# A change to a kernel

A Trainium2 kernel in raw Bass for eight cores. Each change is traced through the code before it is run; then its result is given, and at the end why.

## The inputs

From the reference program:

~~~python
kernel_name = 'mk_seq_postln_d1_jaxref_4096_3df94e'
def setup_inputs(seed: int = 0):
    np.random.seed(seed)
    _w = jnp.asarray
    def _L0_attn_setup():
        import jax, jax.numpy as jnp
        import numpy as np
        import math
        NUM_HEADS = 32
        HEAD_DIM = 128
        HIDDEN = NUM_HEADS * HEAD_DIM
        BATCH = 2
        SEQ = 2048
        def _alibi_slopes(n_heads):
            closest_pow2 = 2 ** math.floor(math.log2(n_heads))
            base = 2.0 ** (-2.0 ** (-(math.log2(closest_pow2) - 3)))
            slopes = [base ** i for i in range(1, closest_pow2 + 1)]
            if closest_pow2 != n_heads:
                extra_base = 2.0 ** (-2.0 ** (-(math.log2(2 * closest_pow2) - 3)))
                n_extra = min(closest_pow2, n_heads - closest_pow2)
                slopes += [extra_base ** i for i in range(1, 2 * n_extra + 1, 2)]
            return jnp.asarray(slopes, dtype=jnp.float32)
        key = jax.random.key(seed)
        k1, k2, k3, k4 = jax.random.split(key, 4)
        hidden_states = jax.random.normal(k1, (BATCH, SEQ, HIDDEN), dtype=jnp.float32)
        Wq = jax.random.normal(k2, (HIDDEN, HIDDEN), dtype=jnp.float32) * 0.02
        Wkv = jax.random.normal(k3, (HIDDEN, 2 * HEAD_DIM), dtype=jnp.float32) * 0.02
        Wo = jax.random.normal(k4, (HIDDEN, HIDDEN), dtype=jnp.float32) * 0.02
        return {'hidden_states': hidden_states, 'Wq': Wq, 'Wkv': Wkv, 'Wo': Wo}
    _L0_attn_in = _L0_attn_setup()
    def _L0_ffn_setup():
        import jax, jax.numpy as jnp
        import numpy as np
        H = 4096
        I = 11008
        B, S = (2, 2048)
        key = jax.random.key(seed)
        k1, k2, k3 = jax.random.split(key, 3)
        x = jax.random.normal(k1, (B, S, H), dtype=jnp.float32)
        w_gate_up = jax.random.normal(k2, (2 * I, H), dtype=jnp.float32) * 0.02
        w_down = jax.random.normal(k3, (H, I), dtype=jnp.float32) * 0.02
        return {'x': x, 'w_gate_up': w_gate_up, 'w_down': w_down}
    _L0_ffn_in = _L0_ffn_setup()
    _d = {
        "L0_attn_hidden_states": _L0_attn_in["hidden_states"],
        "L0_attn_Wq": _L0_attn_in["Wq"],
        "L0_attn_Wkv": _L0_attn_in["Wkv"],
        "L0_attn_Wo": _L0_attn_in["Wo"],
        "L0_ffn_w_gate_up": _L0_ffn_in["w_gate_up"],
        "L0_ffn_w_down": _L0_ffn_in["w_down"],
    }
    _x0 = _d["L0_attn_hidden_states"]
    _d["L0_attn_hidden_states"] = jax.random.normal(jax.random.fold_in(jax.random.key(seed), 1), (4, 2048, 4096), dtype=_x0.dtype)
    del _x0
    return _d
~~~

## The kernel

This version passes the check below. Parts that the changes do not touch are left out, as marked.

~~~python
import math
import numpy as np
import ml_dtypes
import concourse.bass as bass
import concourse.mybir as mybir
from concourse.bass_utils import run_bass_kernel_spmd
F32 = mybir.dt.float32
BF16 = mybir.dt.bfloat16
AF = mybir.ActivationFunctionType
ALU = mybir.AluOpType
B, S, H, NH, HD = 4, 2048, 4096, 32, 128
IC = H // 128
NT = S // 128
II = 11008
NJ = II // 128
EPS = 1e-5
SCALE = HD ** -0.5
NEG = -1.0e30
NCORES = 8
NTOK = 1024
NHC = 8
NBO = 8
NBD = (NJ + 3) // 4
NRES = 30
def _alibi_slopes(n_heads):
    closest_pow2 = 2 ** math.floor(math.log2(n_heads))
    base = 2.0 ** (-(2.0 ** (-(math.log2(closest_pow2) - 3))))
    slopes = [base ** i for i in range(1, closest_pow2 + 1)]
    if closest_pow2 != n_heads:
        extra_base = 2.0 ** (-(2.0 ** (-(math.log2(2 * closest_pow2) - 3))))
        n_extra = min(closest_pow2, n_heads - closest_pow2)
        slopes += [extra_base ** i for i in range(1, 2 * n_extra + 1, 2)]
    return slopes
PERM = [15 - s // 2 if s % 2 == 0 else s // 2 for s in range(NT)]
SLOPES32 = np.asarray(_alibi_slopes(NH), dtype=np.float32)
CONST_VALS = [SCALE, -1.0, 1.0, 0.0, EPS, -0.5]
_NC_CACHE = [None]
def build_program():
    nc = bass.Bass("TRN2", target_bir_lowering=False)
    XO = nc.dram_tensor("XO", [128, IC, NTOK], F32, kind="ExternalInput").ap()
    XZ = nc.dram_tensor("XZ", [2, 128, IC, 512], F32, kind="ExternalInput").ap()
    QW = nc.dram_tensor("QW", [NH, 128, IC, 128], F32, kind="ExternalInput").ap()
    KVW = nc.dram_tensor("KVW", [128, IC, 256], F32, kind="ExternalInput").ap()
    XON = nc.dram_tensor("XON", [8, 128, H], F32, kind="ExternalInput").ap()
    OW = nc.dram_tensor("OW", [NHC, 128, NH, 512], F32, kind="ExternalInput").ap()
    GATE = nc.dram_tensor("GATE", [NJ, 128, IC, 128], F32, kind="ExternalInput").ap()
    UPW = nc.dram_tensor("UPW", [NJ, 128, IC, 128], F32, kind="ExternalInput").ap()
    DWT = nc.dram_tensor("DWT", [NHC, 128, NJ, 512], F32, kind="ExternalInput").ap()
    BPAIR = nc.dram_tensor("BPAIR", [16, 128, S], F32, kind="ExternalInput").ap()
    IDENT = nc.dram_tensor("IDENT", [128, 128], BF16, kind="ExternalInput").ap()
    CONSTS = nc.dram_tensor("CONSTS", [128, len(CONST_VALS)], F32,
                            kind="ExternalInput").ap()
    xa_sp = nc.dram_tensor("xa_sp", [8, 128, H], F32, kind="Internal").ap()
    y_sp = nc.dram_tensor("y_sp", [8, 128, H], F32, kind="Internal").ap()
    h_sp = nc.dram_tensor("h_sp", [NJ, 128, NTOK], BF16, kind="Internal").ap()
    attn_sp = nc.dram_tensor("attn_sp", [NH // 2, 128, S], BF16,
                             kind="Internal").ap()
    OUT = nc.dram_tensor("OUT", [8, 128, H], F32, kind="ExternalOutput").ap()
    ident = nc.alloc_sbuf_tensor("ident", [128, 128], BF16)
    consts = nc.alloc_sbuf_tensor("consts", [128, len(CONST_VALS)], F32)
    for ci, cv in enumerate(CONST_VALS):
        nc.const_aps.register(F32, cv, consts[:, ci:ci + 1])
    def sems(name, n):
        return [nc.alloc_semaphore("s_%s%d" % (name, i)) for i in range(n)]
    s_w0, s_xp, s_qw, s_xz = sems("w0", 4), sems("xp", 16), sems("qw", 3), sems("xz", 8)
    s_bp, s_asp = sems("bp", 2), sems("asp", 2)
    s_qmm, s_qe = nc.alloc_semaphore("s_qmm"), nc.alloc_semaphore("s_qe")
    s_cst, s_kvo = nc.alloc_semaphore("s_cst"), nc.alloc_semaphore("s_kvo")
    s_kv, s_kve = nc.alloc_semaphore("s_kv"), nc.alloc_semaphore("s_kve")
    s_vt, s_vte = nc.alloc_semaphore("s_vt"), nc.alloc_semaphore("s_vte")
    s_ska, s_skb = nc.alloc_semaphore("s_ska"), nc.alloc_semaphore("s_skb")
    s_qk, s_exp = nc.alloc_semaphore("s_qk"), nc.alloc_semaphore("s_exp")
    s_ri = nc.alloc_semaphore("s_ri")
    s_tl, s_tle = nc.alloc_semaphore("s_tl"), nc.alloc_semaphore("s_tle")
    s_th, s_the = nc.alloc_semaphore("s_th"), nc.alloc_semaphore("s_the")
    s_at, s_ot = nc.alloc_semaphore("s_at"), nc.alloc_semaphore("s_ot")
    s_pv, s_ae = nc.alloc_semaphore("s_pv"), nc.alloc_semaphore("s_ae")
    s_atl, s_ow, s_xl = sems("atl", 7), sems("ow", 8), sems("xl", 4)
    s_x67, s_xr = nc.alloc_semaphore("s_x67"), nc.alloc_semaphore("s_xr")
    s_oa = nc.alloc_semaphore("s_oa")
    s_bb = nc.alloc_semaphore("s_bb")
    s_xaA, s_xaB = nc.alloc_semaphore("s_xaA"), nc.alloc_semaphore("s_xaB")
    s_spA, s_spB = nc.alloc_semaphore("s_spA"), nc.alloc_semaphore("s_spB")
    s_sp67, s_ln = nc.alloc_semaphore("s_sp67"), nc.alloc_semaphore("s_ln")
    s_gu, s_hs = sems("gu", 3), sems("hs", 2)
    s_xt, s_xca = nc.alloc_semaphore("s_xt"), nc.alloc_semaphore("s_xca")
    s_xcd = nc.alloc_semaphore("s_xcd")
    s_ff, s_si = nc.alloc_semaphore("s_ff"), nc.alloc_semaphore("s_si")
    s_hd = nc.alloc_semaphore("s_hd")
    s_hr, s_wd, s_yr = sems("hr", 7), sems("wd", 4), sems("yr", 8)
    s_ys, s_yl = sems("ys", 8), sems("yl", 8)
    s_db, s_ya = nc.alloc_semaphore("s_db"), nc.alloc_semaphore("s_ya")
    s_y = nc.alloc_semaphore("s_y")
    s_va, s_rs = nc.alloc_semaphore("s_va"), nc.alloc_semaphore("s_rs")
    s_bs = nc.alloc_semaphore("s_bs")
    s_mv, s_out = nc.alloc_semaphore("s_mv"), nc.alloc_semaphore("s_out")
    s_f1, s_f2 = nc.alloc_semaphore("s_f1"), nc.alloc_semaphore("s_f2")
    NPRE = 5
    QB = 3
    QS = 4
    NFIL = (NH - NPRE) * 2 * IC
    NUN = 256
    def fill_to(u):
        if u >= 228:
            return NFIL
        goal = int(round(NFIL / 228.0 * u))
        if u % 16 >= 12:
            goal = max(goal, (2 * (u // 16 + 2) - NPRE) * 2 * IC)
        return min(goal, NFIL)
    q_lo, q_hi = [0] * NUN, [0] * NUN
    pos = 0
    for u in range(NUN):
        q_lo[u] = pos
        pos = max(pos, min(fill_to(u + 1), (pos // IC + 1) * IC))
        q_hi[u] = pos
    q_done = [range(q_lo[u] // IC, q_hi[u] // IC) for u in range(NUN)]
    width = [128 * (PERM[u % 16] + 1) for u in range(NUN)]
    wide = [w > 1024 for w in width]
    hi_half = [False] * NUN
    n_wide = [0] * NUN
    ska_lo, ska_hi, skb_hi = [0] * NUN, [0] * NUN, [0] * NUN
    a_ska = b_ska = b_skb = cnt = 0
    a_unit = b_unit = -1
    for u in range(NUN):
        if wide[u]:
            cnt += 1
# ... lines 127 to 129 left out
        elif a_unit <= b_unit:
            ska_lo[u] = a_ska
            a_ska, a_unit = u + 1, u
        else:
            hi_half[u] = True
            ska_hi[u], skb_hi[u] = b_ska, b_skb
            b_ska, b_skb, b_unit = u + 1, 0, u
        n_wide[u] = cnt
    qw_cnt = [(i - 2) // QB + 1 for i in range(NH)]
    AB = 64 * 1024
    A0 = 16896
    def at(name, shape, dt, off):
        return nc.alloc_sbuf_tensor_at(name, shape, dt, offset=A0 + off)
# ... lines 143 to 148 left out
    QP = at("QP", [128, QS, NT, 128], BF16, 28672 + AB + QB * 8192)
    Z0 = 28672 + AB + QB * 8192 + QS * 4096
    xz0 = at("xz0", [128, IC, 512], BF16, Z0)
    xz1 = at("xz1", [128, IC, 512], BF16, Z0 + 32768)
    bp = at("bp", [128, 2, S], F32, Z0)
    attnP = at("attnP", [128, 2, 16, 128], BF16, Z0 + 16384)
    ptr = at("ptr", [128, 4, S], BF16, 12288)
    sbs = at("sbs", [128, 3, S], F32, Z0 + 32768)
# ... lines 157 to 185 left out
    YOFF = [0, 114688, 16384, 32768, 49152, 65536, 135168, 151552]
    YJ = [7, 21, 31, 39, 47, 55, 69, 77]
# ... lines 188 to 193 left out
    def yx(i):
        return yxa[:, i] if i < 6 else yxb[:, i - 6]
    def hview(j):
        if j < 14:
            return hres0[:, j]
        if j < 24:
            return hres1[:, j - 14]
        if j < 30:
            return hres2[:, j - 24]
        if j < 62:
            return hres3[:, j - 30]
        return hres4[:, j - 62]
    def xa_chunk(i, hc):
        if i < 4:
            return xaA[:, i, 512 * hc:512 * hc + 512]
        if i == 4:
            return xa4[:, 512 * hc:512 * hc + 512]
        if i == 5 and hc < 6:
            return xa5a[:, 512 * hc:512 * hc + 512]
        if i == 5:
            return xa5b[:, 512 * hc - 3072:512 * hc - 2560]
        return st67[:, i - 6]
    JOBS = ([(0, 0, 1), (1, 0, 1), (2, 0, 1), (0, 1, 2), (1, 1, 2), (2, 1, 2)]
            + [(j, 0, 2) for j in range(3, NJ)])
    NJOB = len(JOBS)
    def job_banks(k):
        if k < 6:
            b = (2 * k) % 8
            return b, b + 1
        b = 4 * (JOBS[k][0] % 2)
        return b, b + 2
    def job_free(k):
        if k < 4:
            return 0
        if k < 6:
            return k - 3
        return (4, 6)[k - 6] if k < 8 else k - 1
    xz = [xz0, xz1]
    pbuf = [pb01[:, 0], pb01[:, 1], pb23[:, 0], pb23[:, 1]]
    attnV = attnT.ap().rearrange("p z h s (r two) -> p z h (s r) two", two=2)
    Kf = Ksb.ap().rearrange("p t r -> p (t r)")
    with (
        nc.psum_tensor("ps", [128, 8 * 512], F32) as ps,
        nc.Block() as blk,
    ):
        def bank(b, n=1):
            return ps[:, b * 512:(b + n) * 512]
        vtp = ps[:, 0:2 * 512].bitcast(BF16)
        tpl = ps[:, 4 * 512:5 * 512].bitcast(BF16)
        tph = ps[:, 5 * 512:6 * 512].bitcast(BF16)
        at_b = bank(6)
        def attn_dst(g):
            c = g % 4
            if g < 56:
                return attnP[:, g // 4 % 2, 4 * c:4 * c + 4, :]
            return attnT[:, c // 2, g // 4, 4 * (c % 2):4 * (c % 2) + 4, :]
        def xt_bank(c):
            b = c % 4 if c < 16 else 6 + c % 2
            return ps[:, 512 * b:512 * b + 512].bitcast(BF16)
        def xt_dst(c):
            i, q = c // 4, c % 4
            return x2T[:, i // 4, 8 * q:8 * q + 8,
                       128 * (i % 4):128 * (i % 4) + 128]
        def qhead_evac(e, src, qh):
            i, half = qh // 2, qh % 2
            p = i // 2
            dst = QP[:, p % QS, 8 * half:8 * half + 8, :].rearrange(
                "p s (r two) -> p s r two", two=2)[:, :, :, i % 2]
            return dst, src.rearrange("p (s r) -> p s r", r=64)
        @blk.gpsimd
        def _(e):
            for g in range(4):
                c = slice(8 * g, 8 * g + 8)
                e.dma_start(kvw[:, c, :], KVW[:, c, :]).then_inc(s_w0[g], 16)
                e.dma_start(qwb[:, 0, c, :], QW[0][:, c, :]).then_inc(s_w0[g], 16)
                e.dma_start(qwb[:, 1, c, :], QW[1][:, c, :]).then_inc(s_w0[g], 16)
                for i in range(4 * g, 4 * g + 4):
                    e.dma_start(xown[:, 2 * i:2 * i + 2, :],
                                XO[:, 2 * i:2 * i + 2, :]).then_inc(s_xp[i], 16)
            e.dma_start(qwb[:, 2], QW[2]).then_inc(s_qw[2], 16)
            e.wait_ge(s_qmm, 2)
            e.dma_start(qwb[:, 0], QW[3]).then_inc(s_qw[0], 16)
            for g in range(4):
                c = slice(8 * g, 8 * g + 8)
                e.dma_start(xz0[:, c, :], XZ[0][:, c, :]).then_inc(s_xz[g], 16)
            e.wait_ge(s_qmm, 4)
            e.dma_start(qwb[:, 1], QW[4]).then_inc(s_qw[1], 16)
            for g in range(4):
                c = slice(8 * g, 8 * g + 8)
                e.dma_start(xz1[:, c, :], XZ[1][:, c, :]).then_inc(s_xz[4 + g], 16)
            for i in range(5, NH):
                e.wait_ge(s_qmm, 2 * (i - 3) + 2)
                e.dma_start(qwb[:, i % QB], QW[i]).then_inc(s_qw[i % QB], 16)
            e.wait_ge(s_qmm, 2 * NH)
            e.wait_ge(s_qk, 16 * 14)
            for n in range(NHC * NBO):
                if n >= NBO:
                    e.wait_ge(s_bb, n - NBO + 1)
                e.dma_start(owb[:, n % NBO],
                            OW[n // NBO][:, 4 * (n % NBO):4 * (n % NBO) + 4, :]
                            ).then_inc(s_ow[n % NBO], 16)
            e.wait_ge(s_spA, 16 * NHC)
            for j in range(NJ):
                if j < 3:
                    e.wait_ge(s_ln, 2 * (j + 1))
                else:
                    e.wait_ge(s_ff, j + 1)
                e.dma_start(gub[:, j % 3, 0], GATE[j]).then_inc(s_gu[j % 3], 16)
                e.dma_start(gub[:, j % 3, 1], UPW[j]).then_inc(s_gu[j % 3], 16)
            for g in range(NHC * NBD):
                hc, k = g // NBD, g % NBD
                j0, j1 = 4 * k, min(NJ, 4 * k + 4)
                if g >= 4:
                    e.wait_ge(s_db, g - 3)
                e.dma_start(wdb[:, g % 4, 0:j1 - j0, :],
                            DWT[hc][:, j0:j1, :]).then_inc(s_wd[g % 4], 16)
        @blk.sync
        def _(e):
            e.dma_start(ident[:], IDENT).then_inc(s_cst, 16)
            e.dma_start(consts[:], CONSTS).then_inc(s_cst, 16)
            e.wait_ge(s_kv, 1)
            e.dma_start(bp[:, 0], BPAIR[0]).then_inc(s_bp[0], 16)
            e.dma_start(bp[:, 1], BPAIR[1]).then_inc(s_bp[1], 16)
            for p in range(16):
                if p < 14:
                    e.wait_ge(s_ska, 16 * (p + 1))
                    e.dma_start(bp[:, p % 2], BPAIR[p + 2]).then_inc(
                        s_bp[p % 2], 16)
                    e.wait_ge(s_at, 4 * (p + 1))
                    e.dma_start(attn_sp[p], attnP[:, p % 2]).then_inc(
                        s_asp[p % 2], 16)
            e.wait_ge(s_qmm, 2 * NH)
            for i in range(14):
                e.wait_ge(s_asp[i % 2], 16 * (i // 2 + 1))
                e.dma_start(attnT[:, :, i].rearrange("p z s r -> p z (s r)"),
                            attn_sp[i].rearrange("p (z c) -> p z c", z=2)
                            ).then_inc(s_atl[i // 2], 16)
            e.wait_ge(s_pv, NUN)
            e.wait_ge(s_at, 64)
            for i in range(4):
                e.dma_start(xaA[:, i, 0:1024], XON[i][:, 0:1024]).then_inc(
                    s_xl[0], 16)
            e.dma_start(xa4[:, 0:1024], XON[4][:, 0:1024]).then_inc(s_xl[1], 16)
            e.dma_start(xa5a[:, 0:1024], XON[5][:, 0:1024]).then_inc(s_xl[1], 16)
            e.dma_start(st67[:], XON[6:8, :, 0:512].rearrange("i p c -> p i c")
                        ).then_inc(s_x67, 16)
            for i in range(4):
                e.dma_start(xaA[:, i, 1024:H], XON[i][:, 1024:H]).then_inc(
                    s_xl[2], 16)
            e.dma_start(xa4[:, 1024:H], XON[4][:, 1024:H]).then_inc(s_xl[3], 16)
            e.dma_start(xa5a[:, 1024:3072], XON[5][:, 1024:3072]).then_inc(
                s_xl[3], 16)
            e.dma_start(xa5b[:], XON[5][:, 3072:H]).then_inc(s_xl[3], 16)
            for hc in range(1, NHC):
                e.wait_ge(s_sp67, 16 * hc)
# ... lines 349 to 360 left out
            for i in range(7):
                dst = (hres3[:, 8 * i:8 * i + 8] if i < 4
                       else hres4[:, 8 * i - 32:8 * i - 24])
                e.dma_start(dst, h_sp[NRES + 8 * i:NRES + 8 * i + 8].rearrange(
                    "j p n -> p j n")).then_inc(s_hr[i], 16)
            for hc in range(NHC):
# ... lines 367 to 382 left out
        def _(e):
            for ic in range(IC):
# ... lines 385 to 389 left out
                for sg in range(2):
                    mm = e.matmul(bank(sg), kvw[:, ic, 0:128],
                                  xown[:, ic, sg * 512:(sg + 1) * 512],
                                  start=st, stop=sp)
                for sg in range(2):
                    mm = e.matmul(bank(2 + sg), kvw[:, ic, 128:256],
                                  xown[:, ic, sg * 512:(sg + 1) * 512],
                                  start=st, stop=sp)
                if sp:
                    mm.then_inc(s_kvo, 1)
                for h in range(2):
                    for sg in range(2):
                        mm = e.matmul(bank(4 + 2 * h + sg), qwb[:, h, ic, :],
                                      xown[:, ic, sg * 512:(sg + 1) * 512],
                                      start=st, stop=sp)
                        if sp:
                            mm.then_inc(s_qmm, 1)
            def q_pre(i):
                e.wait_ge(s_qw[i % QB], 16 * qw_cnt[i])
                b0 = 4 if i % 2 == 0 else 6
                e.wait_ge(s_qe, 2 * (i - 2) + 2)
                for sg in range(2):
                    for ic in range(IC):
                        mm = e.matmul(bank(b0 + sg), qwb[:, i % QB, ic, :],
                                      xown[:, ic, sg * 512:(sg + 1) * 512],
                                      start=ic == 0, stop=ic == IC - 1)
                    mm.then_inc(s_qmm, 1)
            def kv_other(z):
                e.wait_ge(s_kve, 16 if z == 0 else 32)
                for ic in range(IC):
                    if ic % 8 == 0:
                        e.wait_ge(s_xz[4 * z + ic // 8], 16)
                    st, sp = ic == 0, ic == IC - 1
                    e.matmul(bank(2 * z), kvw[:, ic, 0:128], xz[z][:, ic, :],
                             start=st, stop=sp)
                    mm = e.matmul(bank(2 * z + 1), kvw[:, ic, 128:256],
                                  xz[z][:, ic, :], start=st, stop=sp)
                mm.then_inc(s_kv, 1)
# ... lines 428 to 430 left out
            q_pre(4)
            kv_other(1)
            e.wait_ge(s_cst, 32)
            e.wait_ge(s_kve, 36)
            for t in range(16):
                mm = e.transpose(vtp[:, t * 128:(t + 1) * 128], vT[:, t, :],
                                 ident[:])
            mm.then_inc(s_vt, 1)
            for u in range(NUN + 10):
                if u < NUN:
                    p, t = u // 16, u % 16
                    w = width[u]
                    if u == 0:
                        e.wait_ge(s_vte, 1)
                    if t == 0:
                        e.wait_ge(s_qe, 4 * (p + 1))
                    if wide[u] or not hi_half[u]:
                        if ska_lo[u] > 0:
                            e.wait_ge(s_ska, ska_lo[u])
                        for a in range(0, min(w, 1024), 512):
                            b = min(a + 512, w)
                            mm = e.matmul(ps[:, a:b], QP[:, p % QS, t, :],
                                          Kf[:, a:b], start=True, stop=True)
                    if wide[u] or hi_half[u]:
                        if ska_hi[u] > 0:
                            e.wait_ge(s_ska, ska_hi[u])
                        if skb_hi[u] > 0:
                            e.wait_ge(s_skb, skb_hi[u])
                        lo = 1024 if wide[u] else 0
                        for a in range(lo, w, 512):
                            b = min(a + 512, w)
                            mm = e.matmul(ps[:, 1024 - lo + a:1024 - lo + b],
                                          QP[:, p % QS, t, :],
                                          Kf[:, a:b], start=True, stop=True)
                    mm.then_inc(s_qk, 1)
                    for n in range(q_lo[u], q_hi[u]):
                        i, half, ic = NPRE + n // 64, n // IC % 2, n % IC
                        if ic == 0:
                            if half == 0:
                                e.wait_ge(s_qw[i % QB], 16 * qw_cnt[i])
                            e.wait_ge(s_qe, 2 * i + half)
                        mm = e.matmul(bank(7), qwb[:, i % QB, ic, :],
                                      xown[:, ic, half * 512:(half + 1) * 512],
                                      start=ic == 0, stop=ic == IC - 1)
                        if ic == IC - 1:
                            mm.then_inc(s_qmm, 1)
                if 0 <= u - 2 < NUN:
                    v = u - 2
                    nb = PERM[v % 16] + 1
                    e.wait_ge(s_exp, v + 1)
                    if v > 0:
                        e.wait_ge(s_tle, v)
                    else:
                        e.wait_ge(s_qe, 10)
                    for k in range(min(nb, 8)):
                        mm = e.transpose(tpl[:, k * 128:(k + 1) * 128],
                                         pbuf[v % 4][:, k * 128:(k + 1) * 128],
                                         ident[:])
                    mm.then_inc(s_tl, 1)
                    if nb > 8:
# ... lines 491 to 493 left out
                        if g >= 0:
                            e.wait_ge(s_at, g + 1)
                        for k in range(8, nb):
                            mm = e.transpose(tph[:, (k - 8) * 128:(k - 7) * 128],
                                             pbuf[v % 4][:, k * 128:(k + 1) * 128],
                                             ident[:])
                        mm.then_inc(s_th, 1)
                if u >= 9 and u % 4 == 1 and u // 4 - 2 < 64:
                    g = u // 4 - 2
                    e.wait_ge(s_ae, g + 1)
                    e.wait_ge(s_the, min(NUN // 2, 2 * g + 4))
                    if g > 0:
                        e.wait_ge(s_at, g)
                    for c in range(4):
                        mm = e.transpose(tph[:, c * 128:(c + 1) * 128],
                                         at4[:, g % 2, c * 128:(c + 1) * 128],
                                         ident[:])
                    mm.then_inc(s_ot, 1)
                if 0 <= u - 3 < NUN:
                    v = u - 3
                    g, c = v // 4, v % 4
                    nb = PERM[v % 16] + 1
                    e.wait_ge(s_tle, v + 1)
                    if nb > 8:
                        e.wait_ge(s_the, n_wide[v])
                    if c == 0 and g >= 1:
                        e.wait_ge(s_ae, g)
                    for k in range(nb):
                        mm = e.matmul(at_b[:, c * 128:(c + 1) * 128],
                                      ptr[:, v % 4, k * 128:(k + 1) * 128],
                                      Vsb[:, k, :],
                                      start=k == 0, stop=k == nb - 1)
                    mm.then_inc(s_pv, 1)
            def o_block(n, half):
                hc, k = n // NBO, n % NBO
                if half == 0:
                    e.wait_ge(s_ow[n % NBO], 16 * (n // NBO + 1))
                    if hc == 0 and k < 7:
                        e.wait_ge(s_atl[k], 32)
                    if hc == 0 and k == 7:
                        e.wait_ge(s_at, 64)
                    if k == 0 and hc > 0:
                        e.wait_ge(s_xaA, hc)
                elif k == 0 and hc > 0:
                    e.wait_ge(s_xaB, hc)
                for hh in range(4 * k, 4 * k + 4):
                    for i in range(4):
                        mm = e.matmul(
                            bank(4 * half + i),
                            attnV[:, half, hh // 2, 128 * i:128 * i + 128,
                                  hh % 2],
                            owb[:, n % NBO, hh - 4 * k, :],
                            start=hh == 0, stop=hh == NH - 1)
                if half == 1:
                    mm.then_inc(s_bb, 1)
                elif k == NBO - 1:
                    mm.then_inc(s_oa, 1)
            e.wait_ge(s_ska, NUN)
            e.wait_ge(s_skb, NUN // 2)
            o_block(0, 0)
            e.wait_ge(s_ae, 64)
            e.wait_ge(s_tle, NUN)
            e.wait_ge(s_the, NUN // 2)
            e.wait_ge(s_at, 64)
            e.wait_ge(s_qe, 2 * NH)
            for hc in range(NHC - 1):
                if hc > 0:
# ... lines 561 to 567 left out
            def xn_transposes(c):
                n = c // 2
                e.wait_ge(s_ln, n + 1)
                if c < 16:
                    if c < 4:
                        e.wait_ge(s_xaA, NHC)
                    else:
                        e.wait_ge(s_xca, c - 3)
                elif c < 18:
                    e.wait_ge(s_xaB, NHC)
                elif c % 2 == 0:
                    e.wait_ge(s_xca, 16 + (c - 16) // 2)
                else:
                    e.wait_ge(s_xcd, (c - 16) // 2)
                for k in range(8):
# ... lines 583 to 592 left out
            for k in range(NJOB):
# ... lines 594 to 605 left out
                for ic in range(IC):
                    if 1 <= k <= 2 and ic % 8 == 4:
                        c = 16 + 8 * (k - 1) + 2 * (ic // 8)
                        xn_transposes(c)
                        xn_transposes(c + 1)
                    for sg in range(sa, sb):
                        e.matmul(bank(gb + sg - sa), gub[:, j % 3, 0, ic, :],
                                 x2T[:, sg, ic, :],
                                 start=ic == 0, stop=ic == IC - 1)
                    for sg in range(sa, sb):
                        mm = e.matmul(bank(ub + sg - sa), gub[:, j % 3, 1, ic, :],
                                      x2T[:, sg, ic, :],
                                      start=ic == 0, stop=ic == IC - 1)
                mm.then_inc(s_ff, 1)
            def d_block(g, half):
                hc, k = g // NBD, g % NBD
                if half == 0:
                    e.wait_ge(s_wd[g % 4], 16 * (g // 4 + 1))
                    if k == 0:
                        if hc == 0:
                            e.wait_ge(s_hd, NJOB - 1)
                        else:
                            e.wait_ge(s_y, 8 * hc - 4)
                elif k == 0:
                    if hc == 0:
                        e.wait_ge(s_hd, NJOB)
                    else:
                        e.wait_ge(s_y, 8 * hc)
                for j in range(4 * k, min(NJ, 4 * k + 4)):
                    if hc == 0 and half == 0 and j >= NRES and (j - NRES) % 8 == 0:
                        e.wait_ge(s_hr[(j - NRES) // 8], 16)
                    for i in range(4 * half, 4 * half + 4):
                        mm = e.matmul(bank(i), hview(j)[:, 128 * i:128 * i + 128],
                                      wdb[:, g % 4, j - 4 * k, :],
                                      start=j == 0, stop=j == NJ - 1)
# ... lines 641 to 651 left out
        def _(e):
# ... lines 653 to 671 left out
            for u in range(NUN + 4):
# ... lines 673 to 686 left out
                if u < NUN:
# ... lines 688 to 690 left out
                    off = 1024 if hi_half[u] else 0
                    e.wait_ge(s_qk, u + 1)
                    if u >= 3:
                        e.wait_ge(s_exp, u - 2)
# ... lines 695 to 717 left out
            def moments(i0):
                for i in range(i0, i0 + 4):
                    mm = e.bn_aggr(mv[:, i, :], st6[:, i])
                mm.then_inc(s_va, 1)
            def norm(dst, src, i):
                return e.tensor_scalar(dst, src, mv[:, i, 0:1], rstd[:, i:i + 1],
                                       ALU.subtract, ALU.mult)
            for hc in range(NHC):
                if hc == 0:
                    e.wait_ge(s_xl[0], 64)
                if hc == 2:
                    e.wait_ge(s_xl[2], 64)
                e.wait_ge(s_oa, hc + 1)
                for i in range(4):
                    mm = e.tensor_tensor(xa_chunk(i, hc), bank(i),
                                         xa_chunk(i, hc), ALU.add)
                mm.then_inc(s_xaA, 1)
# ... lines 735 to 747 left out
                if hc == 0:
                    e.wait_ge(s_xl[1], 32)
                if hc == 2:
                    e.wait_ge(s_xl[3], 48)
                e.wait_ge(s_x67, 16 * (hc + 1))
                e.wait_ge(s_bb, NBO * (hc + 1))
                for i in range(4, 8):
                    mm = e.tensor_tensor(xa_chunk(i, hc), bank(i),
                                         xa_chunk(i, hc), ALU.add)
                mm.then_inc(s_xaB, 1)
# ... lines 758 to 764 left out
            for n in range(8, 16):
# ... lines 766 to 771 left out
                if n == 12:
                    e.wait_ge(s_xr, 16)
                dst = xn[n % 2]
                c = slice(2048 * (n % 2), 2048 * (n % 2) + 2048)
                if n < 10:
                    mm = norm(dst[:], xa4[:, c], i)
                elif n == 10:
                    mm = norm(dst[:], xa5a[:, 0:2048], i)
                elif n == 11:
                    norm(dst[:, 0:1024], xa5a[:, 2048:3072], i)
                    mm = norm(dst[:, 1024:2048], xa5b[:], i)
                else:
                    mm = norm(dst[:], xr67[:, i - 6, c], i)
                mm.then_inc(s_ln, 1)
            for c in (29, 31):
# ... lines 787 to 791 left out
            for k in range(NJOB):
# ... lines 793 to 796 left out
                if j < NRES:
                    dst = hview(j)
                else:
                    dst = hb[:, j % 2]
                    if j >= NRES + 2:
                        e.wait_ge(s_hs[j % 2], 16 * ((j - NRES) // 2))
                e.tensor_tensor(dst[:, 512 * sa:512 * sb], sgb[:, k % 2, 0:w],
                                bank(ub, sb - sa), ALU.mult).then_inc(s_hd, 1)
            for hc in range(NHC):
                for i in range(8):
# ... lines 807 to 809 left out
                for half in range(2):
                    if half == 0:
                        e.wait_ge(s_ya, hc + 1)
                    else:
                        e.wait_ge(s_db, NBD * (hc + 1))
                    for i in range(4 * half, 4 * half + 4):
                        dst = ybuf[i][:, 3584:H] if hc == NHC - 1 else yx(i)
                        e.tensor_tensor(dst, bank(i), yx(i), ALU.add).then_inc(
                            s_y, 1)
                    e.drain()
                    for i in range(4 * half, 4 * half + 4):
                        dst = ybuf[i][:, 3584:H] if hc == NHC - 1 else yx(i)
                        e.bn_stats(st6[:, i, hc], dst).then_inc(s_bs, 1)
                    if hc < NHC - 1:
                        continue
                    e.drain()
                    moments(4 * half)
                    e.wait_ge(s_rs, 3 + half)
                    for i in range(4 * half, 4 * half + 4):
                        e.scalar_tensor_tensor(nmr[:, i:i + 1], mv[:, i, 0:1], -1.0,
                                               rstd[:, i:i + 1], ALU.mult,
                                               ALU.mult).then_inc(s_mv, 1)
                        e.wait_ge(s_yl[i], 16)
                        norm(ybuf[i][:, 0:2048], ybuf[i][:, 0:2048], i).then_inc(
                            s_f1, 1)
        @blk.scalar
        def _(e):
            for qh in range(2 * NPRE):
                e.wait_ge(s_qmm, qh + 1)
                i = qh // 2
                b0 = 4 if i % 2 == 0 else 6
                dst, src = qhead_evac(e, bank(b0 + qh % 2), qh)
                e.activation(dst, src, AF.Copy, scale=SCALE).then_inc(s_qe, 1)
            for u in range(NUN + 10):
                if 0 <= u - 2 < NUN and wide[u - 2]:
                    v = u - 2
                    w = width[v]
                    e.wait_ge(s_th, n_wide[v])
                    if v >= 4:
                        e.wait_ge(s_pv, v - 3)
                    e.copy(ptr[:, v % 4, 1024:w], tph[:, 0:w - 1024]).then_inc(
                        s_the, 1)
                if u >= 9 and u % 4 == 1 and u // 4 - 2 < 64:
                    g = u // 4 - 2
                    e.wait_ge(s_ot, g + 1)
                    if g % 4 == 0 and 8 <= g < 56:
                        e.wait_ge(s_asp[g // 4 % 2], 16 * (g // 8))
                    if g == 56:
                        e.wait_ge(s_qmm, 2 * NH)
                    e.copy(attn_dst(g), tph[:, 0:512].rearrange(
                        "p (s r) -> p s r", r=128)).then_inc(s_at, 1)
                if u >= NUN:
                    continue
                w = width[u]
                sl = u % 3
                for qh in q_done[u]:
                    qq = 2 * NPRE + qh
                    e.wait_ge(s_qmm, qq + 1)
                    if qq // 4 >= QS:
                        e.wait_ge(s_qk, 16 * (qq // 4 - QS + 1))
                    dst, src = qhead_evac(e, bank(7), qq)
                    e.activation(dst, src, AF.Copy,
                                 scale=SCALE).then_inc(s_qe, 1)
                if wide[u]:
                    e.wait_ge(s_skb, n_wide[u])
                    m = stat[:, sl, 1:2]
                else:
                    e.wait_ge(s_ska, u + 1)
                    m = stat[:, sl, 0:1]
                if u >= 4:
                    e.wait_ge(s_tl, u - 3)
                    if wide[u]:
                        e.wait_ge(s_th, n_wide[u] - 2)
                e.activation(pbuf[u % 4][:, 0:w], sbs[:, sl, 0:w], AF.Exp,
                             bias=m, scale=-1.0,
                             accum_out=srow[:, u % 16:u % 16 + 1]
                             ).then_inc(s_exp, 1)
            def inv_std(i0, n):
                e.wait_ge(s_va, n)
                e.activation(lnv[:, i0:i0 + 4], mv[:, i0:i0 + 4, 1], AF.Ln,
                             bias=EPS)
                e.drain()
                e.activation(rstd[:, i0:i0 + 4], lnv[:, i0:i0 + 4], AF.Exp,
                             scale=-0.5).then_inc(s_rs, 1)
            for hc in range(NHC):
                c = slice(512 * hc, 512 * hc + 512)
# ... lines 896 to 912 left out
            for k in range(NJOB):
# ... lines 914 to 917 left out
                if k >= 2:
                    e.wait_ge(s_hd, k - 1)
                e.activation(sgb[:, k % 2, 0:w], bank(gb, sb - sa),
                             AF.Silu).then_inc(s_si, 1)
                if k < 2:
# ... lines 923 to 932 left out
            for i in range(8):
# ... lines 934 to 937 left out
                e.activation(ybuf[i][:, 2048:H], ybuf[i][:, 2048:H], AF.Identity,
                             bias=nmr[:, i:i + 1], scale=rstd[:, i:i + 1]
                             ).then_inc(s_f2, 1)
                e.wait_ge(s_f2, i + 1)
# ... lines 942 to 945 left out
def _stage_weights(Wq, Wkv, Wo, w_gate_up, w_down):
    QW = np.ascontiguousarray(
        Wq.reshape(IC, 128, NH, 128).transpose(2, 1, 0, 3))
    KVW = np.ascontiguousarray(Wkv.reshape(IC, 128, 256).transpose(1, 0, 2))
    OW = np.ascontiguousarray(
        Wo.reshape(NH, 128, NHC, 512).transpose(2, 1, 0, 3))
    GATE = np.ascontiguousarray(
        w_gate_up[:II].reshape(NJ, 128, IC, 128).transpose(0, 3, 2, 1))
    UPW = np.ascontiguousarray(
        w_gate_up[II:].reshape(NJ, 128, IC, 128).transpose(0, 3, 2, 1))
    DWT = np.ascontiguousarray(
# ... lines 957 to 972 left out
def _own_idx(half):
    return (np.asarray(PERM)[:, None] * 128 + 64 * half
            + np.arange(64)[None, :]).ravel()
def kernel(L0_attn_hidden_states, L0_attn_Wq, L0_attn_Wkv, L0_attn_Wo,
# ... lines 977 to 983 left out
    QW, KVW, OW, GATE, UPW, DWT = _stage_weights(Wq, Wkv, Wo, Wgu, Wd)
    IDENT = np.eye(128, dtype=ml_dtypes.bfloat16)
    CONSTS = np.ascontiguousarray(
        np.broadcast_to(np.asarray(CONST_VALS, dtype=np.float32),
                        (128, len(CONST_VALS))))
    BP = [_bpair_table(0), _bpair_table(1)]
    IDX = [_own_idx(0), _own_idx(1)]
    OTH = [np.sort(IDX[1]), np.sort(IDX[0])]
    in_maps = []
    for c in range(NCORES):
        b, half = c // 2, c % 2
        xT = hid[b].T
        XON = np.ascontiguousarray(hid[b][IDX[half]].reshape(8, 128, H))
        XO = np.ascontiguousarray(
            xT[:, IDX[half]].reshape(IC, 128, NTOK).transpose(1, 0, 2))
        XZ = np.ascontiguousarray(
# ... lines 1000 to 1010 left out
    for c in range(NCORES):
        b, half = c // 2, c % 2
        O = np.asarray(res.results[c]["OUT"])
# ... lines 1014 to 1016 left out
~~~

## The check

Each version is built for the chip and then run in the instruction-level simulator with its race detector on. The run must end, and the outputs must be finite and agree with the reference within bounds. A version can fail by a data race, a semaphore race, a deadlock, NaN or inf, wrong values, a read of memory that it has not written, or a refusal by the build. The simulator fills memory that was never written with NaN and refuses most reads of bytes that still belong to an earlier tile. The race detector takes semaphore waits and drains, with what follows from them, as order. Queue order serves between TensorE's matmuls and transposes, except in the row-tile case below; on another engine it does not order a compute instruction's write after an earlier compute instruction's read, whatever the distance. It also counts as data races, when nothing orders them, two engines on one PSUM bank and 32-partition quadrant, reads included; two matmuls from different row tiles of one tiling mode into one bank and quadrant; and two Pool instructions in which different Q7 cores both read or both write the same 16 partitions, the cores being counted from each operand's start partition. A wait on an engine's compute instruction covers its earlier compute instructions. Most reads of SBUF or PSUM bytes last written under another tensor's name are refused, padding included.

## Change 1, to the kernel above

~~~diff
--- before.py
+++ after.py
@@ -100,12 +100,15 @@
     QS = 4
     NFIL = (NH - NPRE) * 2 * IC
     NUN = 256
+    QSEQ = [(i, half) for i in range(NPRE, NH - 2) for half in range(2)]
+    QSEQ += [(NH - 2, 0), (NH - 1, 0), (NH - 2, 1), (NH - 1, 1)]
     def fill_to(u):
-        if u >= 228:
+        if u >= 246:
             return NFIL
-        goal = int(round(NFIL / 228.0 * u))
+        goal = int(round(NFIL / 246.0 * u))
         if u % 16 >= 12:
-            goal = max(goal, (2 * (u // 16 + 2) - NPRE) * 2 * IC)
+            goal = max(goal, min(NFIL - 2 * IC,
+                                 (2 * (u // 16 + 2) - NPRE) * 2 * IC))
         return min(goal, NFIL)
     q_lo, q_hi = [0] * NUN, [0] * NUN
     pos = 0
@@ -254,8 +257,7 @@
             i, q = c // 4, c % 4
             return x2T[:, i // 4, 8 * q:8 * q + 8,
                        128 * (i % 4):128 * (i % 4) + 128]
-        def qhead_evac(e, src, qh):
-            i, half = qh // 2, qh % 2
+        def qhead_evac(e, src, i, half):
             p = i // 2
             dst = QP[:, p % QS, 8 * half:8 * half + 8, :].rearrange(
                 "p s (r two) -> p s r two", two=2)[:, :, :, i % 2]
@@ -443,7 +445,9 @@
                     if u == 0:
                         e.wait_ge(s_vte, 1)
                     if t == 0:
-                        e.wait_ge(s_qe, 4 * (p + 1))
+                        e.wait_ge(s_qe, min(4 * (p + 1), 2 * NH - 2))
+                    if u == 248:
+                        e.wait_ge(s_qe, 2 * NH)
                     if wide[u] or not hi_half[u]:
                         if ska_lo[u] > 0:
                             e.wait_ge(s_ska, ska_lo[u])
@@ -464,11 +468,12 @@
                                           Kf[:, a:b], start=True, stop=True)
                     mm.then_inc(s_qk, 1)
                     for n in range(q_lo[u], q_hi[u]):
-                        i, half, ic = NPRE + n // 64, n // IC % 2, n % IC
+                        i, half = QSEQ[n // IC]
+                        ic = n % IC
                         if ic == 0:
                             if half == 0:
                                 e.wait_ge(s_qw[i % QB], 16 * qw_cnt[i])
-                            e.wait_ge(s_qe, 2 * i + half)
+                            e.wait_ge(s_qe, 2 * NPRE + n // IC)
                         mm = e.matmul(bank(7), qwb[:, i % QB, ic, :],
                                       xown[:, ic, half * 512:(half + 1) * 512],
                                       start=ic == 0, stop=ic == IC - 1)
@@ -838,9 +843,17 @@
                 e.wait_ge(s_qmm, qh + 1)
                 i = qh // 2
                 b0 = 4 if i % 2 == 0 else 6
-                dst, src = qhead_evac(e, bank(b0 + qh % 2), qh)
+                dst, src = qhead_evac(e, bank(b0 + qh % 2), i, qh % 2)
                 e.activation(dst, src, AF.Copy, scale=SCALE).then_inc(s_qe, 1)
             for u in range(NUN + 10):
+                for m in q_done[u] if u < NUN else ():
+                    i, half = QSEQ[m]
+                    e.wait_ge(s_qmm, 2 * NPRE + m + 1)
+                    if i // 2 >= QS:
+                        e.wait_ge(s_qk, 16 * (i // 2 - QS + 1))
+                    dst, src = qhead_evac(e, bank(7), i, half)
+                    e.activation(dst, src, AF.Copy,
+                                 scale=SCALE).then_inc(s_qe, 1)
                 if 0 <= u - 2 < NUN and wide[u - 2]:
                     v = u - 2
                     w = width[v]
@@ -862,14 +875,6 @@
                     continue
                 w = width[u]
                 sl = u % 3
-                for qh in q_done[u]:
-                    qq = 2 * NPRE + qh
-                    e.wait_ge(s_qmm, qq + 1)
-                    if qq // 4 >= QS:
-                        e.wait_ge(s_qk, 16 * (qq // 4 - QS + 1))
-                    dst, src = qhead_evac(e, bank(7), qq)
-                    e.activation(dst, src, AF.Copy,
-                                 scale=SCALE).then_inc(s_qe, 1)
                 if wide[u]:
                     e.wait_ge(s_skb, n_wide[u])
                     m = stat[:, sl, 1:2]
~~~

### Trace

1. The diff, hunk by hunk.
   - Hunk 1 adds `QSEQ`, the order of the filler half-heads. It moves the end of `fill_to` from unit 228 to 246 and caps the forced goal at `NFIL - 2 * IC`.
   - Hunk 2 makes `qhead_evac` take `(i, half)`; it addresses `QP`.
   - Hunk 3 (TensorE) caps the `s_qe` wait at each pair's start at 62 and adds a wait for 64 at u == 248.
   - Hunk 4 (TensorE) takes `i, half` from `QSEQ`. The bank 7 wait becomes `2 * NPRE + n // IC`.
   - Hunk 5 (ScalarE) adapts the pre-phase call and moves the `q_done` evacuations to the top of iteration u.
   - Hunk 6 removes them from just before the exp.

2. `QSEQ` length. i runs 5..29 with two halves each, which is 50 entries, plus (30,0), (31,0), (30,1), (31,1). That makes 54. `NFIL` = 27·2·32 = 1728 = 54·32, so every `n // IC` indexes inside the list.

3. Schedule of fills, at 1728/246 = 7.024 per unit. One unit stops at the next multiple of 32, so no unit crosses a half.
   - Pair 2 starts at u = 32 and needs 64; the linear goal is far ahead of that.
   - Pair 13 needs 1472 by u = 208. After u = 202 pos is 1426. The forced goal gives 1440 at u = 203 and 1472 at u = 204.
   - Pair 14 needs 1600 by u = 224. pos goes 1538, 1568 (u = 219), 1600 (u = 220).
   - Pair 15 needs 1664 by u = 240. `fill_to(233)` = 1637 lets u = 232 close half 50 at 1632. u = 235 goes from 1651 to 1664 and closes half 51.
   - Half 52 starts at u = 236 and closes at u = 241 (1696). Half 53 closes at u = 245 (1728).
   
   In the old schedule `if u >= 228: return NFIL` put the last fill no later than about u = 227. It now sits at u = 245.

4. Does QK of pair 15 read unwritten halves of `QP`? `qhead_evac` writes `QP[:, p % QS, 8 * half:8 * half + 8, :]`. Half 0 therefore serves t = 0..7 and half 1 serves t = 8..15. At u = 240 the wait is min(64, 62) = 62, that is 10 pre evacuations plus QSEQ 0..51, which ends with (31,0). At u = 248 the wait is 64. Pair 14 waits for 60, through (29,1). Each read has its writes ordered by these lines.

5. Is a `QP` slot overwritten early? Pair 15 uses slot 3, last used by pair 11 (units 176..191). `e.wait_ge(s_qk, 16 * (i // 2 - QS + 1))` gives 16·12 = 192, which is all of them. Writing half 1 during units 240..247 touches rows 8..15 of the slot, while QK reads rows 0..7. These are different bytes.

6. `qwb` slots under the swap. Head 30 is in slot 0 and head 31 in slot 1. The last load, `i = 31`, waits `2 * (31 - 3) + 2` = 58, so both halves of head 28 are finished. No `qwb` load follows, so (30,1) after (31,0) still finds head 30. The `owb` loads wait `s_qmm` 64. The `s_qw` wait is taken at half 0 of each head and precedes that head's half 1.

7. Bank 7 reuse. The old value `2 * i + half` equals 10 + m in natural order. The new `2 * NPRE + n // IC` is 10 + m for QSEQ order too, so half m starts only after evacuation m-1. `o_block` on bank 7 comes after `e.wait_ge(s_qe, 2 * NH)`.

8. Does the moved evacuation deadlock by itself? ScalarE at the top of iteration u waits for the fill of TensorE iteration u. That fill follows QK(u) and precedes the transposes of v = u-2, whose `tph` copy ScalarE makes next. TensorE's needs before the fill (`s_ska`, `s_skb`, via VectorE's `s_exp, u - 2`) refer to earlier exps, and the `s_the` counts refer to ScalarE iterations up to u-1. The new ScalarE order follows TensorE's own order. The moved waits on `s_qmm` and `s_qk` travel with the evacuations. Part of VectorE's loop is left out, so its inner order is not judged; the move alone shows no printed cycle.

9. Which other readers of the filler's total count exist? `s_qmm` ≥ 64 is awaited by GpSimd before `owb`, by sync before the `attnT` loads, and by ScalarE inside its main loop:
   `if g == 56: e.wait_ge(s_qmm, 2 * NH)`.
   The GpSimd and sync waits come after the other work of their queues that attention needs: the last `bp` loads and `attn_sp` stores lie before sync's wait. The ScalarE one lies in the middle of the loop, so the question is which iteration holds it. The condition is `u % 4 == 1` and g = u // 4 - 2 = 56, so u // 4 = 58 and u = 233.

10. Can `s_qmm` reach 64 while ScalarE stands in iteration 233? In the old code the last fill was near unit 227, before 233, so the wait could be met. Now the last two increments belong to halves 52 and 53, in TensorE iterations 241 and 245.
    - ScalarE has done evacuations through half 50 (in iteration 232), so `s_qe` = 61. `q_done[235]` = {51} lies after the blocked wait.
    - TensorE starts half 52 at u = 236 only after `e.wait_ge(s_qe, 62)`. The evacuation that brings 62 is in ScalarE iteration 235, which cannot be reached.
    - Independently, TensorE in iteration 235 handles v = 233 and waits `e.wait_ge(s_exp, 234)`. The exp of unit 233 is issued in ScalarE iteration 233, behind the blocked wait.
    
    At best TensorE issues the fill of u = 235 and brings `s_qmm` to 62, then stops. `s_qmm` cannot pass 62, and the wait asks for 64.

11. Is there another source of `s_qmm` that could break the circle? The printed increments are the pre-phase's final `mm.then_inc(s_qmm, 1)`, `q_pre`, and the filler on TensorE, giving 10 + 54 in all. All of the missing ones are filler. Does the diff edit the wait? The hunk at line 862 begins after the `attn_dst(g)` copy and the hunk at 838 ends before the `s_ot` wait, so the `g == 56` line stands as printed.

12. Weighing. The sequence swap, the split of `QP` and the bank 7 order hold up. The stretched fill does not: ScalarE in iteration 233 waits for filler that TensorE can only do after ScalarE's iterations 233 and 235. Both sides are fixed in program order, so the cycle occurs on every schedule. No data race or wrong operand was found ahead of it. The forecast is that the run stops with ScalarE waiting on `s_qmm` and TensorE waiting on `s_exp` or a wait that depends on it.

Verdict before the run: it deadlocks (chance of passing: 3 in 100).

### Result

The version deadlocked.

~~~text
DeadlockException: Deadlock detected!
simulate(): machine quiescent with 5 timeline(s) still parked — deadlock:
  Core 0: ACT waits for PE, PE waits for ACT.
  Core 0: ACT is stuck at I-34624 (EventSemaphore, just before kernel.py:872): s_qmm (Sem135) is 61 and must be >= 64. PE I-10166 (Matmult, kernel.py:477) would add 1, but comes 25 instructions after I-10141, where PE is stuck; 2 more instructions would add to it.
  Core 0: PE is stuck at I-10141 (EventSemaphore, just before kernel.py:502): s_at (Sem152) is 56 and must be >= 57. ACT I-34625 (TensorCopy, kernel.py:872) would add 1, but comes 1 instruction after I-34624, where ACT is stuck; 7 more instructions would add to it.
  Core 0: DVE is stuck at I-32194 (EventSemaphore, just before kernel.py:681): s_pv (Sem154) is 231 and must be >= 232. PE I-10150 (Matmult, kernel.py:527) would add 1, but comes 9 instructions after I-10141, where PE is stuck; 24 more instructions would add to it.
  Core 0: PL is stuck at I-195 (EventSemaphore, just before kernel.py:294): s_qmm (Sem135) is 61 and must be >= 64. PE I-10166 (Matmult, kernel.py:477) would add 1, but comes 25 instructions after I-10141, where PE is stuck; 2 more instructions would add to it.
  Core 0: SP is stuck at I-987 (EventSemaphore, just before kernel.py:330): s_qmm (Sem135) is 61 and must be >= 64. PE I-10166 (Matmult, kernel.py:477) would add 1, but comes 25 instructions after I-10141, where PE is stuck; 2 more instructions would add to it.
~~~

## Trying a fix

Steps 9 and 10 found it: ACT's `g == 56` wait needs `s_qmm` 64. It reads 61 with PE held at `s_at` 57, one evacuation short of step 10's bound. Pair 14 must bypass `attnT` until filling ends, so it takes the `attnP` and `attn_sp` route.

~~~diff
--- before.py
+++ after.py
@@ -76,5 +76,5 @@
     s_at, s_ot = nc.alloc_semaphore("s_at"), nc.alloc_semaphore("s_ot")
     s_pv, s_ae = nc.alloc_semaphore("s_pv"), nc.alloc_semaphore("s_ae")
-    s_atl, s_ow, s_xl = sems("atl", 7), sems("ow", 8), sems("xl", 4)
+    s_atl, s_ow, s_xl = sems("atl", 8), sems("ow", 8), sems("xl", 4)
     s_x67, s_xr = nc.alloc_semaphore("s_x67"), nc.alloc_semaphore("s_xr")
     s_oa = nc.alloc_semaphore("s_oa")
@@ -248,5 +248,5 @@
         def attn_dst(g):
             c = g % 4
-            if g < 56:
+            if g < 60:
                 return attnP[:, g // 4 % 2, 4 * c:4 * c + 4, :]
             return attnT[:, c // 2, g // 4, 4 * (c % 2):4 * (c % 2) + 4, :]
@@ -325,6 +325,8 @@
                     e.dma_start(attn_sp[p], attnP[:, p % 2]).then_inc(
                         s_asp[p % 2], 16)
+            e.wait_ge(s_at, 60)
+            e.dma_start(attn_sp[14], attnP[:, 0]).then_inc(s_asp[0], 16)
             e.wait_ge(s_qmm, 2 * NH)
-            for i in range(14):
+            for i in range(15):
                 e.wait_ge(s_asp[i % 2], 16 * (i // 2 + 1))
                 e.dma_start(attnT[:, :, i].rearrange("p z s r -> p z (s r)"),
@@ -537,4 +539,5 @@
                         e.wait_ge(s_atl[k], 32)
                     if hc == 0 and k == 7:
+                        e.wait_ge(s_atl[7], 16)
                         e.wait_ge(s_at, 64)
                     if k == 0 and hc > 0:
@@ -866,7 +869,7 @@
                     g = u // 4 - 2
                     e.wait_ge(s_ot, g + 1)
-                    if g % 4 == 0 and 8 <= g < 56:
+                    if g % 4 == 0 and 8 <= g < 60:
                         e.wait_ge(s_asp[g // 4 % 2], 16 * (g // 8))
-                    if g == 56:
+                    if g == 60:
                         e.wait_ge(s_qmm, 2 * NH)
                     e.copy(attn_dst(g), tph[:, 0:512].rearrange(
~~~

Groups 56 to 59 write `attnP` slot 0 after `s_asp[0]` reaches 112, the seventh store. The `s_qmm` wait moves to iteration 249, after the last fill at 245. Sync stores at `s_at` 60 and reloads after `s_asp[0]` 128; block 7 waits for `s_atl[7]`. The risks are the one extra semaphore and a left-out tensor placed over `attnP`. Sync's own later loads follow the finished store, so both risks look small. Chance of passing: 88 in 100.

The patched version passed the check.

The pass confirms that the circle is gone and that the new route for pair 14 holds; the patched version was not run on a chip. It cures the fault and keeps the stretched filler. It gives up pair 14's direct copy into `attnT`. "one evacuation short of step 10's bound" is wrong: `s_qmm` counts finished matmul halves. That `attnT` shares bytes the filler reads was guessed from left-out lines.

## Why change 1 failed

A count must not be awaited ahead of work that its producer still needs. The rule comes from the code and the message. Before the change `if u >= 228: return NFIL` protected the `g == 56` wait: the last filler was issued by u = 227, ahead of ScalarE's iteration 233. A chip would hang too: the Trainium skill's hang guide names an unsatisfiable set of semaphore waits as a cause.

The trace in hindsight. The forecast was right. Steps 9 and 10 decided it.

Step 10 is false in "At best TensorE issues the fill of u = 235 and brings `s_qmm` to 62": TensorE stopped in u = 234, with the count at 61. Its bound that 62 cannot be passed holds.

Step 12 is false in "TensorE waiting on `s_exp` or a wait that depends on it": the message shows a wait on `s_at`, which the ScalarE copy behind the blocked wait would raise. Likely it is `e.wait_ge(s_at, g + 1)` before the wide transposes of v = 232; the lines that set its g are left out.

Step 3 is false in "pos goes 1538": u = 218 starts at 1531 and stops at the next multiple of 32, so pos is 1536 there. Its other fill positions recount correctly, and the slip does not touch the verdict. The patched version's pass supports steps 4 to 8 in the simulator, since the patch leaves the lines they judge unchanged.

To carry over. When a change delays the increments of a semaphore, list every wait for a count that is now reached later, on every engine, and place each one in loop iterations. Such a wait must not block work that the increments it counts still need.
